# A change to a kernel

A Trainium2 kernel in raw Bass. Each change is traced through the code before it is run; then its result is given, and at the end why.

## The inputs

From the reference program:

~~~python
kernel_name = 'mk_seq_postln_d1_jaxref_r4_3ed2c7'
~~~

The reference program's inputs, by name, type and shape:

~~~text
L0_attn_x: float32 [8, 1024, 512]
L0_attn_Wq: float32 [512, 512]
L0_attn_bq: float32 [512]
L0_attn_Wk: float32 [512, 512]
L0_attn_bk: float32 [512]
L0_attn_Wv: float32 [512, 512]
L0_attn_bv: float32 [512]
L0_attn_Wo: float32 [512, 512]
L0_attn_bo: float32 [512]
L0_ffn_gate_w: float32 [1408, 512]
L0_ffn_up_w: float32 [1408, 512]
L0_ffn_down_w: float32 [512, 1408]
L0_ffn_gate_s: float32 [1408]
L0_ffn_up_s: float32 [1408]
L0_ffn_down_s: float32 [512]
~~~

## The kernel

This version passes the check below. Parts that the changes do not touch are left out, as marked.

~~~python
from contextlib import ExitStack
import concourse.bass as bass
from concourse import mybir
ALU = mybir.AluOpType
ACT = mybir.ActivationFunctionType
AX = mybir.AxisListType
F32 = mybir.dt.float32
F32R = mybir.dt.float32r
P = 128
E = 512
H = 16
D = E // H
# ... lines 13 to 16 left out
I = B4 * A8
Q32 = 32
A4 = 4
W_ORDER = (1, 0, 2, 3)
OPENING = 4
INTER = 1408
NJ = INTER // P
# ... lines 24 to 27 left out
OPS = 7
EPS = 1e-5
SCALE = float(D) ** -0.5
def at_least(eng, sem, count):
    if isinstance(count, int) and count <= 0:
        return
    eng.wait_ge(sem, count)
# ... lines 35 to 54 left out
def unit_of(s, lag, count):
    m = s - lag
    return None if isinstance(m, int) and not 0 <= m < count else m
# ... lines 58 to 62 left out
def post_ln_layer(nc, x_cols, x_rows, rope, w_qkvo, biases, ffn_w, scales, down_s, eye, head_mask, out):
    tiles = x_cols.shape[0]
    x1 = nc.dram_tensor("x1_rows", [tiles, P, E], F32, kind="Internal").ap()
# ... lines 66 to 70 left out
    UNITS = tiles // 2
    LAGS = 5
    SLABS = UNITS
# ... lines 74 to 83 left out
    T8, ROWS = 8, 4
    SUPERS = tiles // T8
    x1_cols_supers = x1_cols.rearrange("(n t) f e q c -> n t (f e) (q c)", t=T8)
    x1_supers = x1.rearrange("(n h t) p e -> n h p t e", h=2, t=ROWS)
    out_supers = out.rearrange("(n h t) p e -> n h t p e", h=2, t=ROWS)
    with ExitStack() as ctx:
# ... lines 90 to 107 left out
        lo_top = sb("lo_top", [P, SLABS])
        lo_top1 = sb("lo_top1", [P, 1])
# ... lines 110 to 149 left out
        xr = sb("xr", [P, ROWS, E])
# ... lines 151 to 172 left out
        biased = [sem(f"biased_{w}") for w in "qkv"]
        cos_done = [sem(f"cos_done_{w}") for w in "qk"]
        sin_done = [sem(f"sin_done_{w}") for w in "qk"]
        rotated = [sem(f"rotated_{w}") for w in "qk"]
# ... lines 177 to 183 left out
        res_added, y_done, st_done, aggr_done = sem("res_added"), sem("y_done"), sem("st_done"), sem("aggr_done")
# ... lines 185 to 190 left out
        lo_seen, lo_reduced, lo_joined, flag_set = sem("lo_seen"), sem("lo_reduced"), sem("lo_joined"), sem("flag_set")
# ... lines 192 to 196 left out
        t_done, bhi_done, blo_done = sem("t_done"), sem("bhi_done"), sem("blo_done")
# ... lines 198 to 204 left out
        xr_loaded = [sem(f"xr_loaded{h}") for h in range(2)]
        z_read = [sem(f"z_read{h}") for h in range(2)]
        z_added = [sem(f"z_added{h}") for h in range(2)]
# ... lines 208 to 213 left out
        end_added, end_done = sem("end_added"), sem("end_done")
# ... lines 215 to 233 left out
        A22, A12, A11, S1, S2, S3, S4 = range(OPS)
        P1, P2, P6, P5, P7, P4, P3 = range(OPS)
        WEIGHTS = (A11, A12, S2, S1, S3, A22, S4)
        X_ORDER = (P1, P2, P5, P6, P7, P4, P3)
        def blocks(half, rows):
            return raw[:, rows].rearrange("p t (q k r) -> p k (t q) r", k=KE, r=Q32)[:, half * KH:half * KH + KH]
# ... lines 240 to 244 left out
        T_NEEDED = {P7: 1, P5: 2, P6: 3, P4: 4}
# ... lines 246 to 254 left out
        def run(eng, super_step):
            super_step(0)
            with eng.Fori(1, SUPERS - 1) as n:
                super_step(n)
            super_step(SUPERS - 1)
            super_step(SUPERS)
        def super_of(n, lag):
            m = n - lag
# ... lines 263 to 268 stand in the diff
        @block.sync
        def _(sp):
            for w in W_ORDER:
# ... lines 272 to 295 left out
            def first_of_next_phase():
# ... lines 297 to 301 left out
                sp.wait_ge(f_hi_stored, 2 * 16 * (SLABS // 2))
                sp.dma_start(slot0[:, :, :].bitcast(F32), gu_hi[:, :, 0:HALF].rearrange("o p c -> p o c"))\
# ... lines 304 to 310 stand in the diff
                sp.nop()
                sp.wait_ge(v_stored, 16 * (m + 1))
                sp.dma_start(v8[:, :], v_in2[m]).then_inc(v8_loaded, 16)
            def load_residual(m):
                for t in range(2):
                    at_least(sp, y_done, 2 * (m - 1) + t + 1)
                    sp.dma_start(res[:, t], x_rows2[m, :, t]).then_inc(res_loaded[t], 16)
            def store_x1(m):
                sp.wait_ge(x1_done, 2 * m + 2)
                sp.dma_start(x1_rows2[m], x1_out[:, :]).then_inc(x1_stored, 16)
            def store_x1_cols(m):
                sp.wait_ge(x1_turned, 2 * m + 2)
                for q in range(C):
                    sp.dma_start(x1_cols2[m, :, :, :, q].rearrange("t f e c -> e t f c"),
                                 x1_turn[32 * q:32 * q + 32].rearrange("e t f k r -> e t f (k r)"))\
                      .then_inc(x1_cols_stored, 16)
            def ffn_slabs(s):
                if (m := unit_of(s, 2, UNITS)) is not None:
# ... lines 329 to 334 left out
                if (m := unit_of(s, 1, UNITS)) is not None:
# ... lines 336 to 339 left out
            def load_x(m):
                sp.wait_ge(xhi_done, 2 * m)
                sp.wait_ge(xlo_done, 2 * m)
                sp.dma_start(xc[:, :], x_cols2[m]).then_inc(xc_loaded, 16)
            def store_v(m):
# ... lines 345 to 371 stand in the diff
            def load_slot(i, j):
                sp.dma_start(slots[i][:, :, :].bitcast(F32),
                             gu_hi[:, :, HALF * j:HALF * j + HALF].rearrange("o p c -> p o c"))\
                  .then_inc(slot_loaded[i], 16)
            def load_raw(n, t):
# ... lines 377 to 389 stand in the diff
                        if n == SUPERS - 1 and h == 1 and r >= 2:
                            sp.wait_ge(end_done, r - 1)
                        else:
                            sp.wait_ge(z_done[h], ROWS * n + r + 1)
                    elif r == 0:
                        sp.wait_ge(z_done[h], ROWS * n + ROWS)
                    row = r if isinstance(n, int) else (r + 1) % ROWS
                    sp.dma_start(out_supers[n, h, row], z[:, h, row]).then_inc(out_stored[h], 16)
            def others(n, j):
                now, last, next_ = super_of(n, 0), super_of(n, 1), super_of(n, -1)
                tail = isinstance(n, int) and n == SUPERS
# ... lines 401 to 406 left out
                    load_rows(now, 0)
                if j == 7 and last is not None:
# ... lines 409 to 415 stand in the diff
            def rest_of_attention(j):
                if j == 3:
                    load_residual(UNITS - 1)
                if j in (3, 5, 9):
                    m = {3: UNITS - 3, 5: UNITS - 2, 9: UNITS - 1}[j]
                    store_x1(m)
                    store_x1_cols(m)
# ... lines 423 to 433 left out
            def exact(n):
                now, next_ = super_of(n, 0), super_of(n, -1)
                for j in range(NJ + 1):
                    if now is not None:
                        if isinstance(n, int) and n == 0 and j == 0:
# ... lines 439 to 444 left out
            def load_low(n, j):
                at_least(sp, p_done[P3], NJ * n + j)
                if not (isinstance(n, int) and n == 0 and j == 0):
# ... lines 448 to 477 left out
            sp.wait_ge(f_hi_stored, 2 * 16 * SLABS)
            sp.wait_ge(f_lo_stored, 2 * 16 * SLABS)
            sp.wait_ge(lo_seen, SLABS)
# ... lines 481 to 485 left out
            for h in range(2):
                sp.wait_ge(out_stored[h], 16 * ROWS * SUPERS)
        @block.tensor
        def _(pe):
# ... lines 490 to 505 left out
            def project_heads(s, m, rows=(0, 1)):
                pe.wait_ge(ahi_done, 2 * m + 2)
                pe.wait_ge(alo_done, 2 * m + 2)
                for t in rows:
                    if (now := unit_of(s, 1, UNITS)) is not None:
                        pe.wait_ge(biased[1 - t], 2 * now + 2)
                    else:
                        at_least(pe, y_done, 2 * (m - 1) + t + 1)
                    project(ps_x[2 + t][:, :], aT_hi[:, t], aT_lo[:, t], 3, o_done,
                            isinstance(m, int) and m == 0 and t == 0,
                            next_av=s - 2 if t == 1 and not isinstance(s, int) else None)
            def weigh_values(m):
                if isinstance(m, int):
                    inputs_of_av(m)
                for t in range(2):
                    for b in range(B4):
                        for r in range(2):
                            for c in range(C):
                                rows = slice(64 * r, 64 * r + 64)
                                cols = slice(256 * t + 64 * b, 256 * t + 64 * b + 64)
                                last = pe.matmul(ps_a[32 * c:32 * c + 32, r, cols]
                                                 .rearrange("p (h j) -> p j h", j=A4),
                                                 v8[rows, t, B4 * c + b], pX[rows, t, C * b + c],
                                                 start=True, stop=True, skip_group_check=True)
                last.then_inc(av_done, 1)
            def project_qk(m, t):
                first = isinstance(m, int) and m == 0 and t == 0
                pe.wait_ge(xhi_done, 2 * m + t + 1)
# ... lines 534 to 544 stand in the diff
            def project_v(m):
                for t in range(2):
                    pe.wait_ge(biased[1 - t], 2 * m + 1)
                    project(ps_x[t][:, :], xc_hi[:, t], xc_lo[:, t], 2, proj_done[2],
                            isinstance(m, int) and m == 0 and t == 0)
            def score(m):
                if isinstance(m, int) and m == 0:
# ... lines 552 to 565 left out
            def step(s):
                if (m := unit_of(s, 1, UNITS)) is not None:
                    project_qk(m, 0)
                    project_qk(m, 1)
                    project_v(m)
                straight = isinstance(s, int)
                if (m := unit_of(s, 3, UNITS)) is not None:
                    project_heads(s, m, (0,) if straight else (0, 1))
                if (m := unit_of(s, 2, UNITS)) is not None:
                    weigh_values(m)
                if straight and (m := unit_of(s, 3, UNITS)) is not None:
                    project_heads(s, m, (1,))
                if (m := unit_of(s, 1, UNITS)) is not None:
                    score(m)
            project_qk(0, 0)
# ... lines 581 to 593 stand in the diff
            project_heads(3, 0, (1,))
            score(2)
            unit_steps(pe, step, LAGS, UNITS, 1)
            project_heads(UNITS + 1, UNITS - 2)
            pe.wait_ge(lo_reduced, 1)
            pe.wait_ge(biased[2], 2 * UNITS)
            pe.matmul(ps_x[0][0:1, 0:1], lo_top1[:, :], ones[:, :], start=True, stop=True).then_inc(lo_joined, 1)
            def products(with_lo):
                def product(n, j, i):
# ... lines 603 to 605 left out
                    if i == P1:
# ... lines 607 to 611 left out
                    if isinstance(n, int) and n == 0 and j == 0 and i == P5:
                        pe.wait_ge(sub_done, UNITS)
                    if j == 0:
                        pe.wait_ge(bhi_done, OPS * n + X_ORDER.index(i) + 1)
                        pe.wait_ge(blo_done, OPS * n + X_ORDER.index(i) + 1)
                    if i == P1:
                        if j < 2:
                            at_least(pe, z_read[1], ROWS * (n - 1) + (1, 4)[j])
                        else:
                            pe.wait_ge(hid1_done, c - 1)
                    elif i == P2:
                        if j == 0:
                            at_least(pe, z_read[1], ROWS * (n - 1) + 2)
                        else:
                            pe.wait_ge(c11_done, c)
                    elif i == P5:
                        if j == 0:
                            at_least(pe, z_read[1], ROWS * (n - 1) + 3)
                        else:
                            pe.wait_ge(c12_done, c)
                    elif i == P6:
# ... lines 633 to 650 left out
                def down(out, h, j, r, first, last):
                    rows = slice(r * P, r * P + P)
# ... lines 653 to 765 left out
        def _(act):
            def split_x(m, t):
                act.wait_ge(xc_loaded, 16 * (m + 1))
                at_least(act, proj_done[2], 2 * (m - 1) + t + 1)
                act.activation(xc_hi[:, t], xc[:, t], ACT.Copy).then_inc(xhi_done, 1)
            for w in W_ORDER:
                for k in range(KE):
                    act.wait_ge(w_loaded[w][k], 16)
                    raw = w_raw[:, W_ORDER.index(w) % 2, k]
                    act.activation(*of_kind(w, w_hi[w][:, k], raw), ACT.Copy).then_inc(w_hi_done, 1)
# ... lines 776 to 778 left out
            def spread_k(m, t):
                if isinstance(m, int) and m == 0 and t == 0:
                    act.wait_ge(kX_zeroed, 1)
                act.wait_ge(turned[1], 2 * m + t + 1)
                at_least(act, scores_done, m)
                for c in range(C):
                    last = act.activation(kX[32 * c:32 * c + 32, t, :, c], kT[32 * c:32 * c + 32], ACT.Copy)
                last.then_inc(k_spread, 1)
            def top_of_slab(m):
                act.wait_ge(f_lo_done, m + 1)
                act.activation(f_abs[:, :, :].rearrange("p o c -> p (o c)"),
                               f_lo[:, :, :].rearrange("p o c -> p (o c)").bitcast(F32), ACT.Abs,
                               accum_out=lo_top[:, bass.ds(m, 1)]).then_inc(lo_seen, 1)
            def high_of_slab(m):
                act.wait_ge(f_summed, 4 * m + 4)
                at_least(act, f_hi_stored, 2 * 16 * m)
                at_least(act, f_lo_done, m)
                act.activation(f_hi[:, :, :], f_all[:, 1:10], ACT.Copy).then_inc(f_hi_done, 1)
# ... lines 797 to 812 left out
            def spread_p(m):
                if isinstance(m, int) and m == 0:
# ... lines 815 to 822 left out
            def slabs(s):
                if (m := unit_of(s, 3, UNITS)) is not None:
                    top_of_slab(m)
# ... lines 826 to 841 stand in the diff
                if ending:
                    top_of_slab(UNITS - 2)
                if (m := unit_of(s, 2, UNITS)) is not None:
# ... lines 845 to 871 stand in the diff
                c = NJ * n + j
                act.wait_ge(p_done[P1], c + 1)
                at_least(act, hid1_done, c if j == 0 else c - 1)
                act.activation(sg1[:, j % 2], bank_x[j % 2][:, :], ACT.Copy).then_inc(s1_done, 1)
            def copy_u3(n, j):
                c = NJ * n + j
                act.wait_ge(p_done[P7], c + 1)
                at_least(act, h2lo_done, c + 1 - NJ)
                if isinstance(n, int) and n == 0 and j == 0:
# ... lines 881 to 886 left out
            def high_of_hid1(n, j):
                act.wait_ge(hid1_done, NJ * n + j + 1)
                if j < 4:
                    at_least(act, rows2_done, ROWS * n)
                else:
                    act.wait_ge(down1_done, NJ * n + last_of_slot(j) + 1)
                if isinstance(n, int) and n == 0:
# ... lines 894 to 903 left out
            def copy_u2(n, j):
                act.wait_ge(p_done[P6], NJ * n + j + 1)
                at_least(act, c12_done, NJ * n + j)
                act.activation(u2[:, :], bank_x[j % 2][:, :], ACT.Copy).then_inc(u2_done, 1)
            def high_of_hid2(n, j):
# ... lines 909 to 911 left out
                elif j in (2, 3):
# ... lines 913 to 916 left out
            def high_of_x(n, i):
                act.wait_ge(raw_loaded, 16 * T8 * (n + 1))
                if isinstance(n, int) and n == 0:
                    act.wait_ge(proj_done[2], 2 * UNITS)
                if i in T_NEEDED:
                    act.wait_ge(t_done, 4 * n + T_NEEDED[i])
                at_least(act, p_done[i], NJ * n)
                act.activation(even(x_hi[:, i]), OPERANDS[i], ACT.Copy).then_inc(bhi_done, 1)
            def normalise(n, h):
                act.wait_ge(z_shifted[h], n + 1)
                for r in range(2 if isinstance(n, int) and n == SUPERS - 1 and h == 1 else ROWS):
                    act.activation(z[:, h, r], z[:, h, r], ACT.Identity, bias=z_shift[:, h, r:r + 1],
                                   scale=rs[:, h, r:r + 1]).then_inc(z_done[h], 1)
            def super_step(n):
                now, last, next_ = super_of(n, 0), super_of(n, 1), super_of(n, -1)
                if now is None:
                    normalise(last, 1)
# ... lines 934 to 954 stand in the diff
                        high_of_x(0, P3)
                        silu_of_c11(0, 0)
# ... lines 957 to 977 left out
                for j in range(2, NJ):
                    high_of_hid2(n, j)
                    if next_ is not None and j > 3:
                        high_of_x(next_, X_ORDER[j - 4])
                if is_last(n):
# ... lines 983 to 985 left out
        def _(pool):
            def low_x(m, t):
                pool.wait_ge(xhi_done, 2 * m + t + 1)
                pool.tensor_tensor(xc_lo[:, t], xc[:, t], xc_hi[:, t].bitcast(F32), ALU.subtract).then_inc(xlo_done, 1)
            low_x(0, 0)
            low_x(0, 1)
# ... lines 992 to 1000 left out
            def add_output_bias(m, t):
                pool.wait_ge(res_loaded[t], 16 * (m + 1))
                pool.tensor_tensor(res[:, t], res[:, t], bias[:, 3], ALU.add).then_inc(res_added, 1)
            def rotate(m, t, w):
                pool.wait_ge(biased[w], 2 * m + t + 1)
                pool.wait_ge(rot_loaded, 16 * (m + 1))
                at_least(pool, turned[w], 2 * m + t)
                pool.tensor_tensor(qk_cos[:, w].rearrange("p (h d) -> p h d", h=H),
                                   qk_in[:, w].rearrange("p (h d) -> p h d", h=H),
                                   table_of(m)[:, t, 0].unsqueeze(1).to_broadcast([P, H, D]), ALU.mult)\
                    .then_inc(cos_done[w], 1)
                pool.wait_ge(cos_done[w], 2 * m + t + 1)
                pool.wait_ge(sin_done[w], 2 * m + t + 1)
                pool.tensor_tensor(qk_cos[:, w], qk_cos[:, w], qk_sin[:, w], ALU.add).then_inc(rotated[w], 1)
            def rstd_of(m):
# ... lines 1016 to 1018 left out
                pool.tensor_tensor(var_eps[:, :], mean_var[:, :, 1], eps[:, :], ALU.add).then_inc(eps_done, 1)
                pool.wait_ge(eps_done, m + 1)
                pool.tensor_tensor(rstd[:, :], var_eps[:, :], power[:, :], ALU.pow).then_inc(rstd_done, 1)
            def low_of_slab(m):
                pool.wait_ge(f_hi_done, m + 1)
                at_least(pool, f_lo_stored, 2 * 16 * m)
                at_least(pool, lo_seen, m)
                pool.tensor_tensor(f_lo[:, :, :], f_all[:, 1:10], f_hi[:, :, :].bitcast(F32), ALU.subtract)\
                    .then_inc(f_lo_done, 1)
            def sums_of_slab(m):
# ... lines 1029 to 1033 left out
                pool.tensor_tensor(s1, a21, a22, ALU.add).then_inc(f_summed, 1)
                pool.tensor_tensor(s3, a11, a21, ALU.subtract).then_inc(f_summed, 1)
                pool.wait_ge(f_summed, 4 * m + 1)
                pool.tensor_tensor(s2, s1, a11, ALU.subtract).then_inc(f_summed, 1)
# ... lines 1038 to 1047 stand in the diff
                if (m := unit_of(s, 3, UNITS)) is not None:
# ... lines 1049 to 1088 stand in the diff
                for w in range(2):
                    pool.wait_ge(turned[w], 2 * UNITS)
                pool.tensor_tensor(even(t3), B22, B12, ALU.subtract).then_inc(t_done, 1)
# ... lines 1092 to 1097 stand in the diff
                    for t in range(2):
                        add_output_bias(m + 1, t)
            pool.memset(pw[:, :], -0.5).then_inc(pw_set, 1)
            pool.wait_ge(pw_set, 1)
            def z_power(n, h):
                pool.wait_ge(mv_done[h], n + 1)
                pool.tensor_tensor(rs[:, h], mv[:, h, :, 1], pw[:, :], ALU.pow).then_inc(rs_done[h], 1)
            def add_rows(n, h):
# ... lines 1106 to 1112 stand in the diff
                    add_rows(last, 1)
                    z_power(last, 1)
                    return
# ... lines 1116 to 1120 left out
                if is_last(n):
# ... lines 1122 to 1125 left out
        def _(dve):
            dve.memset(ps_s[:, :, :], 0.0).then_inc(idle_cleared, 1)
            def low_of_weight(w):
                at = W_ORDER.index(w)
                for k in range(KE):
                    dve.wait_ge(w_hi_done, KE * at + k + 1)
                    lo, raw = of_kind(w, w_lo[w][:, k], w_raw[:, at % 2, k])
                    hi, _raw = of_kind(w, w_hi[w][:, k], w_raw[:, at % 2, k])
                    dve.tensor_tensor(lo, raw, hi.bitcast(F32), ALU.subtract).then_inc(w_lo_done, 1)
            def low_x(m, t):
                dve.wait_ge(xhi_done, 2 * m + t + 1)
                dve.tensor_tensor(xc_lo[:, t], xc[:, t], xc_hi[:, t].bitcast(F32), ALU.subtract).then_inc(xlo_done, 1)
# ... lines 1138 to 1151 left out
            dve.tensor_reduce(own4[:, :], ident[:, :].rearrange("p (r j k) -> p j r k", r=2, j=A4), AX.XY,
                              ALU.max).then_inc(own_made, 1)
            dve.wait_ge(bias_made, 2)
            def add_bias(m, t, w):
                n = 2 * m + t
                dve.wait_ge(proj_done[w], n + 1)
                if w < 2:
                    at_least(dve, cos_done[w], n)
                    at_least(dve, sin_done[w], n)
                    bank, out = ps_x[2 * t + 1 - w], qk_in[:, w]
                else:
                    at_least(dve, v_stored, 16 * m)
                    bank, out = ps_x[t], v_in[:, t]
                dve.tensor_tensor(out, bank[:, :], bias[:, w], ALU.add).then_inc(biased[w], 1)
            def sines(m, t, w):
                n = 2 * m + t
                dve.wait_ge(biased[w], n + 1)
                dve.wait_ge(rot_loaded, 16 * (m + 1))
                at_least(dve, rotated[w], n)
                dve.tensor_tensor(qk_sin[:, w].rearrange("p (h z k) -> p h z k", h=H, z=2),
                                  qk_in[:, w].rearrange("p (h z k) -> p h z k", h=H, z=2)[:, :, ::-1],
                                  table_of(m)[:, t, 1].rearrange("p (z k) -> p z k", z=2).unsqueeze(1)
                                  .to_broadcast([P, H, 2, D // 2]), ALU.mult).then_inc(sin_done[w], 1)
            def turn_q(m, t):
                dve.wait_ge(rotated[0], 2 * m + t + 1)
                if isinstance(m, int) and m == 0:
                    dve.wait_ge(halves_stored, 16)
                at_least(dve, scores_done, m)
                dve.transpose(qT[:, t],
                              qk_cos[:, 0].rearrange("p (h d) -> p h d", h=H)).then_inc(turned[0], 1)
            def turn_k(m, t):
                dve.wait_ge(rotated[1], 2 * m + t + 1)
                at_least(dve, k_spread, 2 * m + t)
                dve.transpose(kT[:, :, :].rearrange("p i h -> p h i"),
                              qk_cos[:, 1].rearrange("p (h d) -> p h d", h=H)).then_inc(turned[1], 1)
            scores = ps_s[:, :, :].rearrange("p t (n k) -> p (t n) k", k=H)
            def subtract_top(m):
                dve.wait_ge(scores_done, m + 1)
                at_least(dve, sub_done, m)
                dve.tensor_reduce(top[:, :], scores, AX.X, ALU.max).then_inc(max_done, 1)
                dve.wait_ge(max_done, m + 1)
                at_least(dve, pT_done, 2 * m)
                dve.tensor_tensor(prob[:, :], scores, top[:, :].unsqueeze(2).to_broadcast([P, 2 * Q32, H]),
                                  ALU.subtract).then_inc(sub_done, 1)
            def sums_of_prob(m):
                dve.wait_ge(exp_done, m + 1)
                at_least(dve, over_done, m)
                dve.tensor_reduce(total[:, :], prob[:, :], AX.X, ALU.add).then_inc(sum_done, 1)
                dve.wait_ge(sum_done, m + 1)
                at_least(dve, prob_done, m)
                dve.reciprocal(over[:, :], total[:, :]).then_inc(over_done, 1)
            def scale_prob(m):
                dve.wait_ge(over_done, m + 1)
                dve.tensor_tensor(prob[:, :], prob[:, :], over[:, :].unsqueeze(2).to_broadcast([P, 2 * Q32, H]),
                                  ALU.mult).then_inc(prob_done, 1)
            def turn_prob(m):
                dve.wait_ge(prob_done, m + 1)
                at_least(dve, spread_done, m)
                for t in range(2):
                    dve.transpose(pT[:, t], prob[:, Q32 * t:Q32 * t + Q32].rearrange("p n k -> p (n k)")
                                  .rearrange("p (n k) -> p n k", k=Q32)).then_inc(pT_done, 1)
            def low_of_heads(m):
                at_least(dve, o_done, 2 * m)
                for r in range(2):
                    dve.wait_ge(ahi_done, 2 * m + r + 1)
                    part = [a[:, :, :, :].rearrange("p t b (g r j) -> p r (t b g) j", r=2, j=A4)[:, r]
                            for a in (aT_lo, aT_hi)]
                    dve.tensor_tensor(part[0], ps_a[:, r].rearrange("p (x j) -> p x j", j=A4),
                                      part[1].bitcast(F32), ALU.subtract).then_inc(alo_done, 1)
# ... lines 1221 to 1225 left out
            def turn_x1(m):
                at_least(dve, x1_cols_stored, 16 * C * m)
                for t in range(2):
                    dve.wait_ge(x1_done, 2 * m + t + 1)
# ... lines 1230 to 1237 stand in the diff
                    dve.tensor_tensor(y[:, t], ps_x[2 + t][:, :], res[:, t], ALU.add).then_inc(y_done, 1)
                    dve.wait_ge(y_done, 2 * m + t + 1)
# ... lines 1240 to 1246 stand in the diff
            def step(s):
                now1, now2, now3, now4 = (unit_of(s, lag, UNITS) for lag in (1, 2, 3, 4))
                if (m := now2) is not None:
                    subtract_top(m)
                if (m := now1) is not None:
                    add_bias(m, 0, 1)
                    sines(m, 0, 1)
                if (m := now4) is not None:
                    shift_of(m)
                if (m := now2) is not None:
                    sums_of_prob(m)
                if (m := now1) is not None:
                    add_bias(m, 0, 0)
                    sines(m, 0, 0)
                if (m := now2) is not None:
                    scale_prob(m)
                if (m := now1) is not None:
                    add_bias(m, 1, 1)
                    turn_k(m, 0)
                    sines(m, 1, 1)
                    add_bias(m, 1, 0)
                    turn_q(m, 0)
                    sines(m, 1, 0)
                if (m := now3) is not None:
                    low_of_heads(m)
                if (m := now2) is not None:
                    turn_prob(m)
                if (m := now1) is not None:
                    turn_k(m, 1)
                    turn_q(m, 1)
                if (m := now4) is not None:
# ... lines 1278 to 1283 stand in the diff
                    add_bias(m, 1, 2)
                if (m := now3) is not None:
                    aggregate(m)
            add_bias(0, 0, 1)
            sines(0, 0, 1)
            low_of_weight(W_ORDER[2])
# ... lines 1290 to 1331 stand in the diff
                dve.wait_ge(u3_done, c + 1)
                dve.tensor_tensor(hid2[:, j], bank_y[:, :], hid2[:, j], ALU.add).then_inc(c22_done, 1)
            def sum_c11(n, j):
                c = NJ * n + j
                dve.wait_ge(p_done[P2], c + 1)
                dve.wait_ge(s1_done, c + 1)
                dve.tensor_tensor(sg1[:, j % 2], bank_z[:, :], sg1[:, j % 2], ALU.add).then_inc(c11_done, 1)
            def hidden1(n, j):
# ... lines 1340 to 1343 left out
                if isinstance(n, int) and n == 0 and j == 0:
# ... lines 1345 to 1347 left out
            def sum_c12(n, j):
# ... lines 1349 to 1352 left out
                dve.tensor_tensor(sg2[:, :], bank_y[:, :], u2[:, :], ALU.add).then_inc(c12_done, 1)
# ... lines 1354 to 1369 left out
            def sum_t(n, w):
                dve.wait_ge(raw_loaded, 16 * T8 * (n + 1))
                at_least(dve, t_done, 4 * n + w)
                out, a, b = ((even(t3), B22, B12), (T1, B12, B11), (even(t2), B22, T1), (even(t4), B21, even(t2)))[w]
                dve.tensor_tensor(out, a, b, ALU.subtract).then_inc(t_done, 1)
            def low_of_x(n, i):
                dve.wait_ge(bhi_done, OPS * n + X_ORDER.index(i) + 1)
                dve.tensor_tensor(even(x_lo[:, i]), OPERANDS[i], even(x_hi[:, i]).bitcast(F32), ALU.subtract)\
                   .then_inc(blo_done, 1)
            def read_row(n, h, r):
                if r == 0:
                    at_least(dve, out_stored[h], 16 * ROWS * n)
                    if isinstance(n, int) and n == 0 and h == 1:
# ... lines 1383 to 1387 left out
                else:
                    dve.wait_ge(rows2_done, ROWS * n + r + 1)
                dve.tensor_tensor(z[:, h, r], (acc, acc2)[h][r][:, :], dscale[:, :], ALU.mult).then_inc(z_read[h], 1)
# ... lines 1391 to 1397 stand in the diff
                else:
                    dve.wait_ge(z_added[h], ROWS * n + r + 1)
                dve.bn_stats(st[:, h, r], z[:, h, r]).then_inc(zst_done[h], 1)
            def moments(n, h):
                if isinstance(n, int):
                    dve.wait_ge(zst_done[h], 8 * n + 4)
                for r in range(ROWS):
                    dve.bn_aggr(mv[:, h, r], st[:, h, r]).then_inc(zst_done[h], 1)
                dve.wait_ge(zst_done[h], 8 * n + 8)
                dve.tensor_scalar(mv[:, h, :, 1], mv[:, h, :, 1], EPS, None, ALU.add).then_inc(mv_done[h], 1)
# ... lines 1408 to 1411 left out
            def normalise_row(n, r):
                dve.wait_ge(z_shifted[1], n + 1)
                dve.tensor_scalar(z[:, 1, r], z[:, 1, r], rs[:, 1, r:r + 1], z_shift[:, 1, r:r + 1], ALU.mult, ALU.add)\
                   .then_inc(end_done, 1)
            def between(n, j):
                last, next_ = super_of(n, 1), super_of(n, -1)
                if last is not None:
# ... lines 1419 to 1423 left out
                    if j == 2:
                        stats_of(last, 0, 0)
                        stats_of(last, 0, 1)
                    if j == 3:
                        stats_of(last, 0, 2)
                        stats_of(last, 0, 3)
                    if j == 4:
                        moments(last, 0)
                    if j == 5:
                        shifts(last, 0)
                        stats_of(last, 1, 0)
                        stats_of(last, 1, 1)
# ... lines 1436 to 1442 left out
                if next_ is not None and 7 <= j < 11:
                    sum_t(next_, j - 7)
                if j in (9, 10):
                    low_of_hid2(n, j - 9)
            def rest_of_attention(j):
                if j == 0:
                    low_of_x(0, P4)
                    low_of_x(0, P3)
                    shift_of(UNITS - 3)
                if j == 1:
                    sums_of_prob(UNITS - 1)
                    scale_prob(UNITS - 1)
                if j == 2:
                    add_residual(UNITS - 2)
                    aggregate(UNITS - 2)
# ... lines 1458 to 1460 left out
                if j == 4:
                    add_residual(UNITS - 1)
                    aggregate(UNITS - 1)
# ... lines 1464 to 1468 left out
            def super_step(n):
                now, last, next_ = super_of(n, 0), super_of(n, 1), super_of(n, -1)
                if now is None:
                    read_row(last, 1, 3)
                    add_row(last, 3)
                    for r in range(2, 4):
                        stats_of(last, 1, r)
# ... lines 1476 to 1478 left out
                        normalise_row(last, r)
                    return
# ... lines 1481 to 1494 stand in the diff
                    if j < NJ:
                        sum_c11(n, j)
                    if j == 0 and last is not None:
                        read_row(last, 1, 3)
                    if j > 0:
                        hidden1(n, j - 1)
                        sum_c12(n, j - 1)
                        if first and j == 2:
                            turn_prob(UNITS - 1)
                        if first and j == 3:
                            low_of_heads(UNITS - 1)
# ... lines 1506 to 1511 left out
                for j in range(2, NJ):
                    low_of_hid2(n, j)
                    if next_ is not None and j > 3:
                        low_of_x(next_, X_ORDER[j - 4])
                    if is_last(n):
                        if 4 <= j < 8:
                            read_row(n, 0, j - 4)
                        if j == 8:
                            stats_of(n, 0, 0)
                            stats_of(n, 0, 1)
                        if j == 9:
                            stats_of(n, 0, 2)
                            stats_of(n, 0, 3)
                if is_last(n):
                    moments(n, 0)
                    read_row(n, 1, 0)
                    shifts(n, 0)
# ... lines 1529 to 1536 stand in the diff
            run(dve, super_step)
def kernel(**inputs):
# ... lines 1539 to 1543 left out
    NB, S, _ = x.shape
    TB = S // P
# ... lines 1546 to 1553 left out
    slabs = NB * TB // 2
    ffn = np.concatenate([gate, up, down], axis=2).reshape(P, slabs, FFN // slabs).transpose(1, 0, 2)
# ... lines 1556 to 1580 left out
~~~

## The check

Each version is built for the chip and then run in the instruction-level simulator with its race detector on. The run must end, and the outputs must be finite and agree with the reference within bounds. A version can fail by a data race, a semaphore race, a deadlock, NaN or inf, wrong values, a read of memory that it has not written, or a refusal by the build. The simulator fills memory that was never written with NaN and refuses most reads of bytes that still belong to an earlier tile.

## Change 1, to the kernel above

~~~diff
--- before.py
+++ after.py
@@ -263,6 +263,8 @@
             return None if isinstance(m, int) and not 0 <= m < SUPERS else m
         def is_last(n):
             return isinstance(n, int) and n == SUPERS - 1
+        def rows_of_x1(n, h):
+            return raw[:, 0] if is_last(n) and h == 1 else xr
         def table_of(m):
             return rot1 if isinstance(m, int) and m == 1 else rot
         block = ctx.enter_context(nc.Block())
@@ -304,7 +306,7 @@
                   .then_inc(slot_loaded[0], 16)
             def load_rope(m):
                 for w in range(2):
-                    at_least(sp, rotated[w], 2 * m)
+                    at_least(sp, rotated[w], 2 if m == 2 else 2 * m)
                 sp.dma_start(rot[:, :], rope_halves[m % ROPES]).then_inc(rot_loaded, 16)
             def load_v(m):
                 at_least(sp, av_done, m)
@@ -345,27 +347,37 @@
                 sp.wait_ge(biased[2], 2 * m + 2)
                 sp.dma_start(v_out2[m], v_in[:, :]).then_inc(v_stored, 16)
             def step(s):
+                late = isinstance(s, int) and s == OPENING
                 if s == UNITS:
                     first_of_next_phase()
-                if (m := unit_of(s, 0, UNITS)) is not None and m > 1:
+                if (m := unit_of(s, 0, UNITS)) is not None:
                     load_x(m)
-                if (m := unit_of(s, 2, UNITS)) is not None:
-                    load_v(m)
-                if s > 2:
+                load_v(s - 2)
+                if not late:
                     ffn_slabs(s)
-                if (m := unit_of(s, 4, UNITS)) is not None:
-                    store_x1(m)
-                if (m := unit_of(s, 0, UNITS)) is not None and m > 1:
+                store_x1(s - 4)
+                if late:
+                    ffn_slabs(s)
+                if (m := unit_of(s, 0, UNITS)) is not None:
                     load_rope(m)
-                if (m := unit_of(s, 4, UNITS)) is not None:
-                    store_x1_cols(m)
-                if (m := unit_of(s, 2, UNITS)) is not None:
-                    load_residual(m)
-                if (m := unit_of(s, 1, UNITS)) is not None:
-                    store_v(m)
-                if s == 1 or s == 2:
-                    ffn_slabs(s)
-            for s in range(UNITS + 1):
+                store_x1_cols(s - 4)
+                load_residual(s - 2)
+                store_v(s - 1)
+            store_v(0)
+            load_x(2)
+            ffn_slabs(1)
+            load_v(0)
+            load_rope(2)
+            load_residual(0)
+            store_v(1)
+            load_x(3)
+            ffn_slabs(2)
+            load_v(1)
+            load_rope(3)
+            ffn_slabs(3)
+            load_residual(1)
+            store_v(2)
+            for s in range(OPENING, UNITS + 1):
                 step(s)
             ffn_slabs(UNITS + 1)
             load_v(UNITS - 1)
@@ -377,13 +389,15 @@
                 at_least(sp, blo_done, OPS * n)
                 sp.dma_start(raw[:, t // ROWS, t % ROWS], x1_cols_supers[n, t]).then_inc(raw_loaded, 16)
             def load_rows(n, h):
-                if h == 0:
+                if is_last(n) and h == 1:
+                    sp.wait_ge(blo_done, OPS * SUPERS)
+                elif h == 0:
                     at_least(sp, z_added[1], ROWS * n)
                 else:
                     sp.wait_ge(z_added[0], ROWS * n + ROWS)
                 if isinstance(n, int) and n == 0 and h == 0:
                     sp.wait_ge(av_done, UNITS)
-                sp.dma_start(xr[:, :, :], x1_supers[n, h]).then_inc(xr_loaded[h], 16)
+                sp.dma_start(rows_of_x1(n, h)[:, :, :], x1_supers[n, h]).then_inc(xr_loaded[h], 16)
             def store(n, h):
                 for r in range(ROWS):
                     if isinstance(n, int):
@@ -409,7 +423,7 @@
                     store(last, 0)
                 if j == 10 and last is not None:
                     store(last, 1)
-                if j == NJ and is_last(n):
+                if j == 3 and is_last(n):
                     load_rows(n, 1)
                 if isinstance(n, int) and n == 0:
                     rest_of_attention(j)
@@ -534,11 +548,15 @@
                 pe.wait_ge(xlo_done, 2 * m + t + 1)
                 if t == 0:
                     at_least(pe, biased[2], 2 * m - 1)
+                elif isinstance(m, int) and m == 1:
+                    pe.wait_ge(biased[1], 2)
                 else:
                     at_least(pe, y_done, 2 * (m - 3) + 1)
                 project(ps_x[2 * t][:, :], xc_hi[:, t], xc_lo[:, t], 1, proj_done[1], first)
                 if t == 0:
                     at_least(pe, biased[2], 2 * m)
+                elif isinstance(m, int) and m == 1:
+                    pe.wait_ge(biased[0], 2)
                 else:
                     at_least(pe, y_done, 2 * (m - 3) + 2)
                 project(ps_x[2 * t + 1][:, :], xc_hi[:, t], xc_lo[:, t], 0, proj_done[0], first)
@@ -581,13 +599,13 @@
             project_qk(0, 1)
             project_v(0)
             project_qk(1, 0)
+            project_qk(1, 1)
             score(0)
-            project_qk(1, 1)
             project_v(1)
+            project_qk(2, 0)
             score(1)
-            project_qk(2, 0)
+            project_qk(2, 1)
             weigh_values(0)
-            project_qk(2, 1)
             project_v(2)
             project_heads(3, 0, (0,))
             weigh_values(1)
@@ -826,16 +844,21 @@
                 if (m := unit_of(s, 2, UNITS)) is not None:
                     high_of_slab(m)
             def step(s):
-                ending = isinstance(s, int) and s == UNITS
-                slabs(s)
+                late, ending = (isinstance(s, int) and s == n for n in (OPENING, UNITS))
+                if not late:
+                    slabs(s)
                 if (m := unit_of(s, 3, UNITS)) is not None:
                     high_of_heads(m)
+                if late:
+                    top_of_slab(s - 3)
                 if (m := unit_of(s, 2, UNITS)) is not None:
                     exponent(m)
                 if (m := unit_of(s, 4, UNITS)) is not None:
                     normalise_x1(m)
                 if (m := unit_of(s, 1, UNITS)) is not None:
                     spread_k(m, 0)
+                if late:
+                    high_of_slab(s - 2)
                 if (m := unit_of(s, 0, UNITS)) is not None:
                     split_x(m, 0)
                     split_x(m, 1)
@@ -845,27 +868,25 @@
                     spread_p(m)
                 if (m := unit_of(s, 1, UNITS)) is not None:
                     spread_k(m, 1)
-                if ending:
-                    high_of_slab(UNITS - 1)
             split_x(1, 0)
+            split_x(1, 1)
             spread_k(0, 0)
-            split_x(1, 1)
             spread_k(0, 1)
+            spread_k(1, 0)
             exponent(0)
-            spread_k(1, 0)
             split_x(2, 0)
+            split_x(2, 1)
             spread_k(1, 1)
-            split_x(2, 1)
             spread_p(0)
             high_of_slab(0)
             exponent(1)
+            spread_k(2, 0)
             top_of_slab(0)
             high_of_heads(0)
-            spread_k(2, 0)
-            high_of_slab(1)
             split_x(3, 0)
             split_x(3, 1)
             spread_p(1)
+            high_of_slab(1)
             spread_k(2, 1)
             unit_steps(act, step, LAGS, UNITS, 1)
             def copy_s1(n, j):
@@ -934,21 +955,22 @@
                     return
                 first = isinstance(n, int) and n == 0
                 if first:
+                    high_of_x(0, P1)
                     high_of_heads(UNITS - 2)
+                    high_of_x(0, P2)
+                    high_of_slab(UNITS - 1)
+                    high_of_x(0, P5)
                     top_of_slab(UNITS - 1)
-                    high_of_x(0, P1)
-                    high_of_x(0, P2)
+                    high_of_x(0, P6)
+                    high_of_x(0, P7)
                     exponent(UNITS - 1)
                     act.wait_ge(power_set, 3)
                     act.activation(table[:, :], ones[:, :], ACT.Silu)
-                    high_of_x(0, P5)
                     act.wait_ge(scale_loaded, 16)
                 for j in range(NJ + 1):
                     if j > 0:
                         copy_u3(n, j - 1)
                     if first and j == 0:
-                        high_of_x(0, P6)
-                        high_of_x(0, P7)
                         copy_s1(0, 0)
                         high_of_x(0, P4)
                         copy_u2(0, 0)
@@ -1038,10 +1060,10 @@
                 pool.wait_ge(f_summed, 4 * m + 3)
                 pool.tensor_tensor(s4, a12, s2, ALU.subtract).then_inc(f_summed, 1)
             def step(s):
-                ending = isinstance(s, int) and s == UNITS
+                late, ending = (isinstance(s, int) and s == n for n in (OPENING, UNITS))
                 if (m := unit_of(s, 4, UNITS)) is not None:
                     rstd_of(m)
-                if (m := unit_of(s, 2, UNITS)) is not None:
+                if (m := unit_of(s, 2, UNITS)) is not None and not late:
                     low_of_slab(m)
                 if (m := unit_of(s, 1, UNITS)) is not None:
                     rotate(m, 0, 1)
@@ -1049,40 +1071,40 @@
                     add_output_bias(m, 0)
                 if (m := unit_of(s, 1, UNITS)) is not None:
                     rotate(m, 0, 0)
+                    if late:
+                        sums_of_slab(s - 2)
                     rotate(m, 1, 1)
+                    if late:
+                        low_of_slab(s - 2)
                     rotate(m, 1, 0)
-                if ending:
-                    sums_of_slab(UNITS - 1)
                 if (m := unit_of(s, 3, UNITS)) is not None:
                     add_output_bias(m, 1)
                 if (m := unit_of(s, 0, UNITS)) is not None:
                     low_x(m, 0)
                     low_x(m, 1)
-                if ending:
-                    low_of_slab(UNITS - 1)
-                elif (m := unit_of(s, 1, UNITS)) is not None:
+                if (m := unit_of(s, 1, UNITS)) is not None and not ending:
                     sums_of_slab(m)
             for t in range(2):
                 rotate(0, t, 1)
                 rotate(0, t, 0)
-            for t in range(2):
-                rotate(1, t, 1)
-                rotate(1, t, 0)
+            rotate(1, 0, 1)
+            rotate(1, 0, 0)
+            rotate(1, 1, 1)
             low_x(2, 0)
+            rotate(1, 1, 0)
             low_x(2, 1)
+            rotate(2, 0, 1)
             sums_of_slab(0)
+            rotate(2, 0, 0)
             low_of_slab(0)
-            rotate(2, 0, 1)
+            rotate(2, 1, 1)
             add_output_bias(0, 0)
-            rotate(2, 0, 0)
-            sums_of_slab(1)
-            rotate(2, 1, 1)
-            low_of_slab(1)
             rotate(2, 1, 0)
-            add_output_bias(0, 1)
             low_x(3, 0)
             low_x(3, 1)
-            sums_of_slab(2)
+            sums_of_slab(1)
+            low_of_slab(1)
+            add_output_bias(0, 1)
             unit_steps(pool, step, LAGS, UNITS, 1)
             def first_sums_of_x():
                 pool.wait_ge(raw_loaded, 16 * T8)
@@ -1092,6 +1114,8 @@
                 pool.wait_ge(t_done, 1)
                 pool.tensor_tensor(T1, B12, B11, ALU.subtract).then_inc(t_done, 1)
             first_sums_of_x()
+            sums_of_slab(UNITS - 1)
+            low_of_slab(UNITS - 1)
             for m in range(UNITS - 3, UNITS):
                 rstd_of(m)
                 if m < UNITS - 1:
@@ -1106,7 +1130,7 @@
                 pool.wait_ge(xr_loaded[h], 16 * (n + 1))
                 for r in range(2 if isinstance(n, int) and n == SUPERS - 1 and h == 1 else ROWS):
                     pool.wait_ge(z_read[h], ROWS * n + r + 1)
-                    pool.tensor_tensor(z[:, h, r], z[:, h, r], xr[:, r], ALU.add).then_inc(z_added[h], 1)
+                    pool.tensor_tensor(z[:, h, r], z[:, h, r], rows_of_x1(n, h)[:, r], ALU.add).then_inc(z_added[h], 1)
             def super_step(n):
                 now, last = super_of(n, 0), super_of(n, 1)
                 if now is None:
@@ -1230,8 +1254,8 @@
                     dve.transpose(x1_turn[:, t].rearrange("p f k r -> p k f r"),
                                   x1_out[:, t].rearrange("p (k f e) -> p k f e", k=KE, f=KE))\
                        .then_inc(x1_turned, 1)
-            def add_residual(m):
-                for t in range(2):
+            def add_residual(m, rows=(0, 1)):
+                for t in rows:
                     dve.wait_ge(o_done, 2 * m + t + 1)
                     dve.wait_ge(res_added, 2 * m + t + 1)
                     at_least(dve, x1_done, 2 * (m - 1) + t + 1)
@@ -1240,7 +1264,7 @@
                     at_least(dve, aggr_done, 2 * (m - 1) + t + 1)
                     dve.bn_stats(stats[:, t], y[:, t]).then_inc(st_done, 1)
                 at_least(dve, shift_done, m)
-                dve.wait_ge(st_done, 2 * m + 2)
+                dve.wait_ge(st_done, 2 * m + rows[-1] + 1)
             def aggregate(m):
                 for t in range(2):
                     dve.bn_aggr(mean_var[:, t], stats[:, t]).then_inc(aggr_done, 1)
@@ -1278,6 +1302,10 @@
                     turn_x1(m)
                 if (m := now1) is not None:
                     add_bias(m, 0, 2)
+                if isinstance(s, int) and s == UNITS:
+                    add_bias(UNITS - 1, 1, 2)
+                    add_residual(UNITS - 3, (0,))
+                    return
                 if (m := now3) is not None:
                     add_residual(m)
                 if (m := now1) is not None:
@@ -1290,42 +1318,58 @@
             add_bias(0, 0, 0)
             sines(0, 0, 0)
             add_bias(0, 1, 1)
+            low_x(1, 0)
+            add_bias(0, 0, 2)
             turn_k(0, 0)
-            low_x(1, 0)
             sines(0, 1, 1)
-            add_bias(0, 0, 2)
+            add_bias(0, 1, 2)
+            low_x(1, 1)
             add_bias(0, 1, 0)
-            add_bias(0, 1, 2)
             sines(0, 1, 0)
             turn_k(0, 1)
             turn_q(0, 0)
-            low_x(1, 1)
             add_bias(1, 0, 1)
             sines(1, 0, 1)
             turn_q(0, 1)
             add_bias(1, 0, 0)
             sines(1, 0, 0)
-            subtract_top(0)
             add_bias(1, 1, 1)
             turn_k(1, 0)
             sines(1, 1, 1)
-            sums_of_prob(0)
+            subtract_top(0)
+            add_bias(1, 0, 2)
             add_bias(1, 1, 0)
             turn_q(1, 0)
             sines(1, 1, 0)
+            sums_of_prob(0)
+            add_bias(1, 1, 2)
+            turn_k(1, 1)
             scale_prob(0)
-            turn_k(1, 1)
+            turn_q(1, 1)
+            add_bias(2, 0, 1)
+            sines(2, 0, 1)
             turn_prob(0)
-            turn_q(1, 1)
-            add_bias(1, 0, 2)
-            add_bias(1, 1, 2)
+            add_bias(2, 0, 0)
+            sines(2, 0, 0)
+            subtract_top(1)
+            turn_k(2, 0)
+            add_bias(2, 1, 1)
+            sums_of_prob(1)
+            sines(2, 1, 1)
+            turn_q(2, 0)
+            low_of_heads(0)
+            add_bias(2, 1, 0)
             low_of_weight(W_ORDER[3])
-            step(3)
+            scale_prob(1)
+            sines(2, 1, 0)
+            turn_prob(1)
+            turn_k(2, 1)
+            turn_q(2, 1)
+            add_bias(2, 0, 2)
+            add_bias(2, 1, 2)
+            add_residual(0)
+            aggregate(0)
             unit_steps(dve, step, LAGS, UNITS, 1)
-            low_of_heads(UNITS - 2)
-            subtract_top(UNITS - 1)
-            dve.wait_ge(lo_seen, SLABS)
-            dve.tensor_reduce(lo_top1[:, :], lo_top[:, :], AX.X, ALU.max).then_inc(lo_reduced, 1)
             def sum_c22(n, j):
                 c = NJ * n + j
                 dve.wait_ge(p_done[P5], c + 1)
@@ -1391,7 +1435,7 @@
             def add_row(n, r):
                 dve.wait_ge(xr_loaded[1], 16 * (n + 1))
                 dve.wait_ge(z_read[1], ROWS * n + r + 1)
-                dve.tensor_tensor(z[:, 1, r], z[:, 1, r], xr[:, r], ALU.add).then_inc(end_added, 1)
+                dve.tensor_tensor(z[:, 1, r], z[:, 1, r], rows_of_x1(n, 1)[:, r], ALU.add).then_inc(end_added, 1)
             def stats_of(n, h, r):
                 if isinstance(n, int) and n == SUPERS - 1 and h == 1 and r >= 2:
                     dve.wait_ge(end_added, r - 1)
@@ -1481,14 +1525,20 @@
                 first = isinstance(n, int) and n == 0
                 if first:
                     low_of_x(0, P1)
+                    low_of_heads(UNITS - 2)
+                    add_residual(UNITS - 3, (1,))
+                    aggregate(UNITS - 3)
                     low_of_x(0, P2)
+                    low_of_x(0, P5)
+                    dve.wait_ge(lo_seen, SLABS)
+                    dve.tensor_reduce(lo_top1[:, :], lo_top[:, :], AX.X, ALU.max).then_inc(lo_reduced, 1)
+                    sum_t(0, 2)
                     dve.wait_ge(lo_joined, 1)
                     dve.tensor_scalar(inexact[0:1, :], ps_x[0][0:1, 0:1], 0.0, None, ALU.is_gt).then_inc(flag_set, 1)
-                    low_of_x(0, P5)
-                    sum_t(0, 2)
-                    sum_t(0, 3)
+                    subtract_top(UNITS - 1)
                     low_of_x(0, P6)
                     low_of_x(0, P7)
+                    sum_t(0, 3)
                 for j in range(NJ + 1):
                     if j > 0:
                         sum_c22(n, j - 1)
@@ -1529,8 +1579,8 @@
                     read_row(n, 1, 1)
                     stats_of(n, 1, 0)
                     read_row(n, 1, 2)
+                    stats_of(n, 1, 1)
                     add_row(n, 2)
-                    stats_of(n, 1, 1)
                 else:
                     for r in range(3):
                         read_row(n, 1, r)
~~~

### Trace

1. Hunks in order.
 - `rows_of_x1` returns `raw[:, 0]` for the last super's h=1, else `xr`.
 - `load_rope(2)` waits for `rotated` 2 instead of 4.
 - The SP opening is unrolled for steps 0 to 3, and `step` starts at 4 with a `late` form.
 - `load_rows` and the call at j=3 follow `rows_of_x1`.
 - `project_qk(1, 1)` gains `biased` waits on `ps_x[2]` and `ps_x[3]`.
 - PE, ACT, Pool and DVE openings are reordered.
 - Slab UNITS-1 work moves behind the first FFN operands.
 - `add_residual` takes `rows`. DVE's step UNITS returns early, and its tail moves into `super_step(0)`.
 - `add_row`/`add_rows` read the new source. `stats_of(n, 1, 1)` moves before `add_row(n, 2)`.

2. Does `raw[:, 0]` have the right shape, and is it free? `load_raw` indexes `raw[:, t // ROWS, t % ROWS]`, so `raw[:, 0]` has ROWS rows like `xr`. Readers of `raw` are `sum_t`, `high_of_x`, `low_of_x` and, for super 0, Pool's `first_sums_of_x`. The last low of the last super gives `blo_done` = 7*SUPERS. It waits for all 7 `bhi_done` of that super, and those wait for `t_done`, so all visible reads are behind the wait. No next super reloads `raw`. Those lows belong to super SUPERS-2's work, so SP's wait at j=3 is met. Readers in `add_rows(last, 1)` and `add_row` wait for `xr_loaded[1]` 16*SUPERS. In DVE's tail `last` is the integer SUPERS-1, so it names `raw` too.

3. Banks in the opening. K and Q of row 1 use `ps_x[2]`, `ps_x[3]`. For m=1 the y wait is non-positive. The new `biased[1]` 2 and `biased[0]` 2 close the reads by `add_bias(0, 1, *)`, now that `score(0)` comes later. For m=2, `score(1)` stands before `project_qk(2, 1)`. Spread and turned K/Q of unit 1 follow its biased reads 4. `project_qk(2, 0)` waits `biased[2]` 3 and 4. `project_heads(3, 0)` waits `biased` 6. These are closed.

4. DVE from the start, with counts. `add_bias(0,1,1)` needs `cos_done[1]` 1, from Pool's first rotate. `low_x(1,0)` needs `xhi_done` 3: ACT `split_x(1,0)` after `proj_done[2]` 1. Of the biased reads, PE's v(0) needs only `biased[1]` 1 and `biased[0]` 1. `low_x(1,1)` needs `proj_done[2]` 2, the same. `turn_k(0,1)` needs `rotated[1]` 2 and `k_spread` 1, and ACT spreads (0,0) right after the two splits. `add_bias(1,1,1)` needs PE (1,1), whose waits are `xlo_done` 4 and `biased` 2, all earlier. `subtract_top(0)` follows `score(0)`. No cycle.

5. Middle of the opening. `turn_q(1,1)` needs Pool `rotate(1,1,0)` behind `low_x(2,0)`: `xhi_done` 5, from `split_x(2,0)` after `exponent(0)`, with `load_x(2)` issued after `store_v(0)`. `subtract_top(1)` needs `score(1)`: `k_spread` 4 from ACT, which needs `turned[1]` 4, already past. `sums_of_prob(1)` needs `exponent(1)`, behind `high_of_slab(0)`, hence `sums_of_slab(0)`, which Pool reaches after `rotate(2,0,1)`; DVE has issued `sines(2,0,1)`. `turn_q(2,1)` needs `add_output_bias(0,0)`, whose load is SP's after rope 2. `add_residual(0)` row 1 needs Pool past `low_of_slab(1)`. ACT `high_of_slab(1)` follows `spread_p(1)`, and `ffn_slabs(2)` handles slab traffic. All producers precede.

6. V traffic: `add_bias(1,*,2)` needs `v_stored` 16, issued first. `add_bias(2,0,2)` needs 32; SP's `store_v(1)` waits `biased[2]` 4. `weigh_values(1)` needs `load_v(1)`, which waits `av_done` 1. `load_v(2)` in step 4 follows `store_v(2)`.

7. Rope 2 early. Unit 1 uses `rot1`, so the last reader of `rot` before unit 2 is unit 0, and `rotated` 2 covers both cosine and sine reads. It also follows `turn_q(0,0)`, hence `halves_stored` 16. But is `rot_loaded` still unambiguous? Unit 1 waits for 32. The old wait of 4 forced rope 1 to have landed before rope 2 was issued. With 2, printed code allows rope 2's increments while rope 1 is in flight, if the prelude issues rope 1 without a wait. The Trainium skill's DMA page warns that two DMAs in flight on one semaphore can pass a count early. The prelude lines that fill ropes 0 and 1 are left out. Already there, unit 0's wait of 16 needs an ordering against rope 1. The point stays open and cannot be charged to unseen lines.

8. Step 4. Pool: rotate(3,0,1), rotate(3,0,0), sums 2, rotate(3,1,1), low 2, rotate(3,1,0), sums 3. ACT: heads 1, top 1, exponent 2, normalise 0, spread_k(3,0), high 2. Low 2 needs `f_hi_done` 3; high 2 needs `f_hi_stored` 64, from `ffn_slabs(3)` in the opening, and `normalise_x1(0)` needs `shift_of(0)`, early in DVE's step. SP's `store_x1(0)` before `ffn_slabs(4)` needs only that. Each slab appears once: 0 and 1 in the opening, 2 and 3 in step 4, then one per step.

9. Step UNITS on DVE. Before `return` come `add_bias(UNITS-1, 1, 2)` and residual row 0; row 1 and `aggregate` follow in `super_step(0)`. `st_done` waits are 2m+1 then 2m+2, both exact. PE's `project_heads(UNITS+1, UNITS-2)` needs `y_done` 2(UNITS-3)+2, and DVE gives this before waiting on `lo_joined`.

10. First super. ACT: P1, heads, P2, high slab, P5, top slab, P6. Pool: two t sums, then slab sums and low. P5 needs `t_done` 2; top slab needs `f_lo_done` UNITS, met from ACT's earlier high slab. DVE's `lo_seen` wait follows low P5, and `sum_t(0, 2)` comes after it, before ACT's P6 result is needed. `exponent(UNITS-1)` follows the flag and `subtract_top`. P4 needs `t_done` 4, issued before the j loop. Acyclic.

11. SP's `ffn_slabs(UNITS+1)` now waits for work behind `raw_loaded`. If the first raw loads came after it, this would hang. `first_of_next_phase()` runs at step UNITS but its middle lines are left out, so the placement is unseen. Aliases of x_hi or the t buffers with slab buffers are unseen too.

12. Tail: `stats_of(n,1,1)` needs Pool's add of row 1, which needs the load at j=3 and `read_row(n,1,1)`, both earlier. It closes.

13. No fault is established by printed lines. The riskiest new access by data is the read of `raw[:, 0]`, closed by `sp.wait_ge(blo_done, OPS * SUPERS)`. What is left is the possible ambiguity of `rot_loaded`, then a hang if raw loads sit late. The version is expected to pass, with the semaphore race the main alternative.

Verdict before the run: it passes the check (chance of passing: 62 in 100).

### Result

The version failed with a semaphore race.

~~~text
SemaphoreRace: Pool (I-10388) waits for semaphore $232 xr_loaded1 >= 112, which can be met by SP (I-2167) (incremented it to 112) and also by SP (I-2171) (incremented it to 128): on hardware the wait may pass after either.
~~~

## Trying a fix

In `add_rows`, Pool waits for `16 * (n + 1)`: 112 belongs to super 6, and SP's 128 to super 7, the last. The old `load_rows(7, 1)` waited for `z_added[0]` 32, which apparently put it behind Pool's super 6 work. The change's branch waits only for `blo_done` 56, reached during super 6, so at `j == 3` the second load can overtake both Pool's wait and the first load's completion. Separate buffers do not separate counts on `xr_loaded[1]`. A repair must wait for `z_added[1]` 28. At `j == 3` that likely risks deadlock with later products; after `store(last, 1)` at `j == 10` those sums are already needed. The shortened wait of `load_rope(2)` has the same slip against rope 1, so it gets `rot_loaded` 32.

~~~diff
--- before.py
+++ after.py
@@ -308,4 +308,6 @@
                 for w in range(2):
                     at_least(sp, rotated[w], 2 if m == 2 else 2 * m)
+                if m == 2:
+                    sp.wait_ge(rot_loaded, 32)
                 sp.dma_start(rot[:, :], rope_halves[m % ROPES]).then_inc(rot_loaded, 16)
             def load_v(m):
@@ -392,4 +394,5 @@
                 if is_last(n) and h == 1:
                     sp.wait_ge(blo_done, OPS * SUPERS)
+                    sp.wait_ge(z_added[1], ROWS * n)
                 elif h == 0:
                     at_least(sp, z_added[1], ROWS * n)
@@ -424,5 +427,5 @@
                 if j == 10 and last is not None:
                     store(last, 1)
-                if j == 3 and is_last(n):
+                if j == 10 and is_last(n):
                     load_rows(n, 1)
                 if isinstance(n, int) and n == 0:
~~~

Pool raises `z_added[1]` to 28 only after its wait for 112, so the increment to 128 is ordered after that wait. At `j == 10` the preceding store already needs those sums, so the wait should add no cycle, and the load still precedes its tail readers. The `rot_loaded` wait needs only ropes 0 and 1, likely issued in the prelude. The remaining risk is a second fault in the reordered opening or in left-out lines, such as a slab hang or alias. Chance of passing: 80 in 100.

The patched version passed the check.

The pass confirms the new wait in `load_rows` and the call moved to `j == 10`, taken together, as a cure; whether `j == 3` would deadlock was not run, and no chip was. "A repair must wait for `z_added[1]` 28" is too strict: a wait by SP for `xr_loaded[1]` 112 before the last load would also do, since the increment to 128 would then be ordered after the increments that Pool's wait counted. That repair was not run. The call at `j == 10` gives up most of the earlier issue. That `load_rope(2)` "has the same slip" is a guess: what fills rope 1's table is left out, so the wait for 32 is not proven needed. The store's path from `z_done` to those sums also crosses left-out lines.

## Why change 1 failed

A later increment is safe once it is ordered after the wait that did not count it, or after the increments that the wait counted. Before the change, `load_rows(7, 0)` waited for super 6's sums and Pool's adds of super 7 followed that load, so the last load came late enough. On a chip the Trainium skill's DMA page applies: two loads in flight can fill a count early, and Pool could add rows of `xr` that have not landed.

The trace in hindsight. Step 2 went wrong. It asked whether `raw[:, 0]` was free and closed on "Readers in `add_rows(last, 1)` and `add_row` wait for `xr_loaded[1]` 16*SUPERS". It looked only at the waits for the new load, not at the previous one for 16*(SUPERS-1) on the same semaphore.

The branch that the last load no longer takes showed the gap: `sp.wait_ge(z_added[0], ROWS * n + ROWS)` protected `xr` and also ordered the loads against Pool's wait. With another buffer, only the data part became needless.

The same step said all seven `bhi_done` wait for `t_done`. Only the four operands in `T_NEEDED` do; the conclusion about `raw` stands. Step 13 went wrong in turn: the printed lines of `load_rows` and `add_rows` show a last load that no printed wait orders after Pool's wait for 112 or after the load counted there, and closing the read of `raw[:, 0]` did not close the race. Step 8's "2 and 3 in step 4" holds only for the slab sums: the high and low parts of slab 3 come a step later, which does no harm.

Step 7 applied the right rule to `rot_loaded`, but not to `xr_loaded[1]`. The failing run's message did not name `rot_loaded`, and the patched version adds a wait there. The hang suspected in step 11 did not appear, and the patched version leaves those lines alone.

To carry over. When a DMA load gets its own buffer and its buffer-reuse wait is replaced, check that the new load's increment is still ordered after the consumer's wait for the previous load on the same semaphore, or after the increments that this wait counts. Disjoint destinations do not separate the counts.
